# A change to a kernel

A Trainium2 kernel in raw Bass. Each change is traced through the code before it is run; then its result is given, and at the end why.

## The inputs

The reference program's inputs, by name, type and shape:

~~~text
x: float32 [8, 112, 256]
ctx_1024: float32 [8, 375, 256]
condB_tau: float32 [8]
fside_BxS2_0: float32 [8, 375]
condB_pt: float32 [8]
_lenS2: int32 [8]
L0_xcond_Wq: float32 [256, 256]
L0_xcond_bq: float32 [256]
L0_xcond_Wk: float32 [256, 256]
L0_xcond_bk: float32 [256]
L0_xcond_Wv: float32 [256, 256]
L0_xcond_bv: float32 [256]
L0_xcond_Wo: float32 [256, 256]
L0_xcond_bo: float32 [256]
L0_ffn_w1: float32 [1024, 256]
L0_ffn_conv_w: float32 [1024, 1, 3]
L0_ffn_conv_b: float32 [1024]
L0_ffn_w2: float32 [256, 1024]
L1_xcond_W_a: float32 [256, 256]
L1_xcond_W_c: float32 [256, 512]
L1_ffn_W1: float32 [8, 256, 1024]
L1_ffn_b1: float32 [8, 1024]
L1_ffn_W2: float32 [8, 1024, 256]
L1_ffn_b2: float32 [8, 256]
L1_ffn_Wr: float32 [256, 8]
L1_ffn_br: float32 [8]
~~~

## The kernel

This version passes the check below. Parts that the changes do not touch are left out, as marked.

~~~python
import concourse.bass as bass
from concourse import mybir
from contextlib import ExitStack, nullcontext
def pixart_block(nc, A, out):
    fp32 = mybir.dt.float32
    bf16 = mybir.dt.bfloat16
    i32 = mybir.dt.int32
    ALU = mybir.AluOpType
    ACT = mybir.ActivationFunctionType
    X = mybir.AxisListType.X
    B, T, D = A["x"].shape
    L = A["ctx_1024"].shape[1]
    NH, DK = 16, 16
    KT = 3
    LT = L // KT
    DC = D // 128
    HM = NH // DC
    HG = 4
    NG = NH // HG
    F0 = A["w1T"].shape[1] // DC
    M0 = F0 // 128
    NE, _, F1 = A["L1_ffn_W1"].shape
    M1 = F1 // 128
    FB = F1 + D
# ... lines 25 to 27 left out
    TERMS = [(0, 0), (0, 1), (0, 2), (1, 0), (1, 1), (2, 0)]
    KS = 16 * len(TERMS)
    KD = KS + 3
    KX = KD + 3
# ... lines 32 to 35 left out
    with ctx:
        def sb(name, shape, dt=fp32):
            return ctx.enter_context(nc.sbuf_tensor(name, shape, dt))
        def sem(name):
            return ctx.enter_context(nc.semaphore(name))
        def dram(name, shape, dt=fp32):
            return nc.dram_tensor(name, shape, dt).ap()
        d_k = [dram(f"d_k{i}", [DC, 3, 128, L], bf16) for i in range(2)]
        d_q = [dram(f"d_q{i}", [DC, 3, 128, T], bf16) for i in range(2)]
        d_nm = [dram(f"d_nm{i}", [3 * NH, T], bf16) for i in range(2)]
        d_delta = dram("d_delta", [B, 3, L], bf16)
        d_mask = dram("d_mask", [B, 3 * L])
        d_x3 = dram("d_x3", [B, T, D])
        d_xn3 = dram("d_xn3", [B, T, D])
        d_eb = dram("d_eb", [3, NE, FB], bf16)
        XW = 2 * D + 2
        d_xs = dram("d_xs", [NB * 128, XW])
        EW = DC * F1 + M1 * D
        W = sb("W", [128, NE, EW])
        late = W[:, :, :].rearrange("p e n -> p (e n)")
        LATE0 = 3 * EW
        taken = [LATE0]
        def carve(words):
            a = taken[0]
# ... lines 60 to 67 stand in the diff
        kr = carve(DC * L).rearrange("p (m l) -> p m l", m=DC)
        kt3 = carve(3 * DC * L // 2).bitcast(bf16).rearrange("p (m t l) -> p m t l", t=3, m=DC)
        nat_f = [W[:, 2, i * 2048:(i + 1) * 2048] for i in range(2)]
        qw_a = [W[:, 1, i * 2048:(i + 1) * 2048] for i in range(2)]
        eb3 = W[0:NE, 0, 2048:2048 + 3 * FB // 2].bitcast(bf16).rearrange("e (t f) -> e t f", t=3)
        WqT = sb("WqT", [128, DC, DC, 128])
        WkT = sb("WkT", [128, DC, DC, 128])
        WvT = sb("WvT", [128, DC, D])
        WoT = sb("WoT", [128, DC, D])
        WcT = sb("WcT", [128, 2 * DC, D])
        Wa = sb("Wa", [128, DC, D])
        w1T = sb("w1T", [128, DC, F0], bf16)
        w2T = sb("w2T", [128, M0, D], bf16)
        C_ID, C_BQ, C_BK, C_BV, C_CW, C_CB, C_WR, C_TAU, C_BO, C_BR, C_END = CONST_COLS
        consts = sb("consts", [128, C_END])
        idf = consts[:, C_ID:C_BQ]
        bq = consts[:, C_BQ:C_BK]
        bk = consts[:, C_BK:C_BV]
# ... lines 86 to 91 left out
        br_b = consts[0:T, C_BR:C_END]
        bk4 = sb("bk4", [128, DC])
        idb = sb("idb", [128, 128], bf16)
        onesf = sb("onesf", [128, 128])
        onesb = sb("onesb", [128, 128], bf16)
# ... lines 97 to 105 stand in the diff
        hold = sb("hold", [128, HOLD])
        used = [0]
        def hb(rows, *dims, dt=fp32):
            n = 1
            for d in dims:
                n *= d
            words = n if dt == fp32 else (n + 1) // 2
            a = used[0]
            used[0] += words
            assert used[0] <= HOLD, used[0]
            v = hold[0:rows, a:a + words]
# ... lines 117 to 131 left out
        on = hb(T, D)
# ... lines 133 to 139 left out
        for n in range(4):
            cxT[(B + n) % 4] = hb(128, DC, L)
        FREE = used[0] - DC * L
        cx_t = hb(LT, KT, D)
        x2 = hb(T, D)
        zero = hb(128, D + 1)
# ... lines 146 to 151 stand in the diff
        xn2T = hb(128, DC, T)
        tT = hb(128, DC, T)
        cT = hb(128, DC, T)
        thx = hb(T, D)
        scr = hb(T, L)
        big = W[:, NE - 1, :]
# ... lines 158 to 163 left out
        used[0] = 0
        xall = hb(T, B, XW)
        w8 = hb(T, B, NE)
        thr, cmp1 = (hb(128, NE, NB - NE + 1) for _ in range(2))
# ... lines 168 to 171 left out
        assert used[0] <= FREE
# ... lines 173 to 177 left out
        oh, m_d3, m_e3, base = (hb(T, B, NE) for _ in range(4))
# ... lines 179 to 181 left out
        nblk, bs = (hb(128, NE) for _ in range(2))
# ... lines 183 to 188 left out
        ebt = w2T[0:3 * NE, :, :].rearrange("p m d -> p (m d)")[:, 0:FB]
        lgall = sb("lgall", [T, B, NE])
        mx = sb("mx", [T, NH])
        rs = sb("rs", [T, NH])
        nr = sb("nr", [T, NH])
        nm = sb("nm", [T, 3, NH], bf16)
        nmT = sb("nmT", [3 * NH, T], bf16)
# ... lines 196 to 220 left out
        wscl_made = sem("wscl_made")
        win_loaded = sem("win_loaded")
        mask_written = sem("mask_written")
# ... lines 224 to 227 left out
        delta_made = sem("delta_made")
        bk4_made = sem("bk4_made")
# ... lines 230 to 232 left out
        const_loaded = sem("const_loaded")
# ... lines 234 to 242 left out
        eb_loaded = sem("eb_loaded")
# ... lines 244 to 257 left out
        idents = sem("idents")
        iota_made = sem("iota_made")
        k_evac = sem("k_evac")
        k_ps = sem("k_ps")
        k_written = sem("k_written")
        kh_made = sem("kh_made")
# ... lines 264 to 269 stand in the diff
        m_e = sem("m_e")
        m_iota = sem("m_iota")
        m_oh = sem("m_oh")
        m_slots = sem("m_slots")
        msk_loaded = sem("msk_loaded")
# ... lines 275 to 289 left out
        prep_loaded = sem("prep_loaded")
# ... lines 291 to 309 left out
        filled = sem("filled")
# ... lines 311 to 346 left out
        ln_rstd = [sem(f"ln_rstd{i}") for i in range(4)]
# ... lines 348 to 358 left out
        def _(sp):
            def rows(b):
# ... lines 361 to 364 left out
                sp.dma_start(x0[b % 2][:, :], A["x"][b]).then_inc(x_loaded, 16)
            @batch
            def p_ctx(b):
# ... lines 368 to 370 left out
                sp.dma_start(cxT[b % 4][:, :, :], A["ctxT"][b]).then_inc(cxT_loaded[b % 4], 16)
            @batch
            def p_rows(b):
                if b > 0:
                    rows(b)
            @batch
            def p_stackk(b):
# ... lines 378 to 385 stand in the diff
                for lo, n in ((0, 3), (48, 2), (80, 1)):
                    sp.dma_start(kst[b % 2][lo:lo + 16 * n].rearrange("p (m h) l -> p m (h l)", m=DC), src[0:16 * n]).then_inc(kst_loaded, 16)
                sp.dma_start(kst[b % 2][KS:KD], d_delta[b].unsqueeze(1).to_broadcast([3, NH, L])).then_inc(kst_loaded, 16)
            @batch
            def p_stackq(b):
# ... lines 391 to 394 left out
                for r, (tq, _) in enumerate(TERMS):
                    sp.dma_start(qst[b % 2][16 * r:16 * r + 16].rearrange("p (m h) l -> p m (h l)", m=DC),
                         src[16 * tq:16 * tq + 16]).then_inc(qst_loaded, 16)
            @batch
            def a_stack(b):
# ... lines 400 to 402 left out
                sp.dma_start(qst[b % 2][KD:KX].rearrange("p h t -> p (h t)"), d_nm[b % 2].rearrange("(t h) n -> t (h n)", t=3)).then_inc(nm_loaded, 16)
            @batch
            def u_cx(b):
                if b >= 1:
                    sp.wait_ge(c_ps, b)
                sp.dma_start(cx_t[:, :, :], A["ctx_1024"][b].rearrange("(k p) d -> p k d", p=LT)).then_inc(cxt_loaded, 16)
            @batch
            def u_mask(b):
                if b == 0:
                    sp.wait_ge(mask_written, 16)
# ... lines 413 to 426 left out
            def w_mask(b):
                if b == 0:
                    sp.wait_ge(gauss_made, 1)
                    sp.dma_start(d_mask, prep8[:, 3:6, :].rearrange("b k l -> b (k l)")).then_inc(mask_written, 16)
            @batch
            def w_eb(b):
                if b == 0:
# ... lines 434 to 440 stand in the diff
            rows(0)
            p_ctx(0)
            sp.dma_start(WkT[:, :, :, :], A["WkT"]).then_inc(wk_loaded, 16)
# ... lines 444 to 455 stand in the diff
                if i >= 3:
                    p_ctx(i + 1)
                w_eb(i)
                p_rows(i + 2)
                u_mask(i - 1)
# ... lines 461 to 468 stand in the diff
            sp.dma_start(ebt, d_eb.rearrange("t e f -> (t e) f")).then_inc(ebt_loaded, 16)
            sp.wait_ge(x3_stored, 16 * (B - 1))
            sp.wait_ge(xn3_stored, 16 * (B - 1))
            sp.dma_start(xall[:, 0:B - 1, 0:D], d_xn3[0:B - 1].rearrange("b t d -> t b d")).then_inc(mx_loaded, 16)
            sp.dma_start(xall[:, 0:B - 1, D:2 * D], d_x3[0:B - 1].rearrange("b t d -> t b d")).then_inc(mx_loaded, 16)
# ... lines 474 to 487 left out
        def _(pe):
# ... lines 489 to 494 left out
            def w_sum(b):
                if b == 0:
                    pe.wait_ge(ones_made, 1)
                    pe.wait_ge(wsum_made, 2)
                    mm(pU[:, 0:2], onesf[:, :], wsum[:, :], True, True).then_inc(prep_ps, 1)
            @batch
            def w_bo(b):
                if b == 0:
                    pe.wait_ge(wlate_loaded, 16 * 3)
                    for k in range(DC):
                        last = mm(pU[0:T, 0:D], bv[:, k:k + 1].to_broadcast([128, T]), WoT[:, k, :], k == 0, k == DC - 1)
                    last.then_inc(prep_ps, 1)
            @batch
            def p_cxT(b):
                if b == 0:
                    pe.wait_ge(const_loaded, 16)
# ... lines 511 to 515 left out
                for k in range(DC):
                    last = tr(pAB[:, k, 384:384 + T], xn0[:, 128 * k:128 * k + 128], idf)
                last.then_inc(xn0T_ps, 1)
            @batch
            def p_k(b):
# ... lines 521 to 524 left out
                for m in range(DC):
                    for k in range(DC):
                        last = mm(pAB[:, m, 0:L], WkT[:, k, m, :], cxT[b % 4][:, k, :], k == 0, k == DC - 1)
# ... lines 528 to 537 left out
                last.then_inc(v_ps, 1)
                for m in range(DC):
                    for k in range(DC):
                        last = mm(pAB[:, 1, D + T * m:D + T * m + T], WqT[:, k, m, :], xn0T[:, k, :], k == 0, k == DC - 1)
                last.then_inc(q_ps, 1)
# ... lines 543 to 548 stand in the diff
                    pe.wait_ge(exp_done, KT * NG * b - 2 + h)
                if h >= 3:
                    pe.wait_ge(mx_done, NH * b + h - 2)
                mm(pS[h % 3][0:T, 0:L], qst[b % 2][0:KD, h, :], kst[b % 2][0:KD, h, :], True, True).then_inc(s_ps, 1)
            @batch
            def a_max(b):
# ... lines 555 to 557 left out
                tr(pOb[0:3 * NH, 0:T], nm[:, :, :].rearrange("p t h -> p (t h)"), idb).then_inc(nmT_ps, 1)
            @batch
            def a_scoresT(b, g):
                if g == 0:
                    pe.wait_ge(nm_loaded, 16 * (b + 1))
                for t in range(KT):
# ... lines 564 to 566 left out
                    for j in range(HG):
                        last = mm(pS[n % 3][0:LT, T * j:T * j + T], kst[b % 2][0:KX, HG * g + j, LT * t:LT * t + LT],
                                  qst[b % 2][0:KX, HG * g + j, :], True, True)
# ... lines 570 to 582 left out
            def t_oT(b):
# ... lines 584 to 586 left out
                for g in range(NG):
                    last = tr(pC[0:T, 128 * g:128 * g + 128], osb[:, T * g:T * g + T], idf)
                last.then_inc(oT_ps, 1)
            @batch
            def t_onT(b):
                pe.wait_ge(on_ready, b + 1)
                for k in range(DC):
                    last = tr(pC[:, T * k:T * k + T], on[:, 128 * k:128 * k + 128], idf)
# ... lines 595 to 602 left out
            def t_xqT(b):
                pe.wait_ge(xq_ready, b + 1)
                for k in range(DC):
                    tr(pCb[:, T * k:T * k + T], xq[:, 128 * k:128 * k + 128], idb)
# ... lines 607 to 620 left out
            def t_amcT(b):
                pe.wait_ge(amc_ready, b + 1)
                tr(pC[0:T, 0:128], amc[:, :], idf).then_inc(amcT_ps, 1)
# ... lines 624 to 634 left out
            def u_xn2T(b):
# ... lines 636 to 640 left out
                for k in range(DC):
                    last = tr(pU[:, T * k:T * k + T], xm[:, 128 * k:128 * k + 128], idf)
# ... lines 643 to 651 left out
            def u_sc(b):
                pe.wait_ge(t_sb, b + 1)
                for k in range(DC):
                    last = mm(pU[0:T, 0:L], tT[:, k, :], cxT[b % 4][:, k, :], k == 0, k == DC - 1)
                last.then_inc(sc_ps, 1)
            @batch
            def u_alT(b):
                pe.wait_ge(al_ready, b + 1)
                for t in range(KT):
                    last = tr(pU[0:LT, T * t:T * t + T], al[:, LT * t:LT * t + LT], idf)
# ... lines 662 to 678 left out
            def u_router(b):
                pe.wait_ge(xn3_ready, b + 1)
                pe.wait_ge(thx_ready, b + 1)
                for k in range(DC):
                    last = tr(pU[:, T * k:T * k + T], xm[:, 128 * k:128 * k + 128], idf)
# ... lines 684 to 688 left out
            for i in range(-1, B + 3):
# ... lines 690 to 697 left out
                u_sc(i - 3)
                a_scores(i - 1, 0)
                t_onT(i - 2)
                a_scores(i - 1, 1)
                a_scores(i - 1, 2)
# ... lines 703 to 710 stand in the diff
                a_scores(i - 1, 8)
                t_xqT(i - 2)
                u_alT(i - 3)
                a_scores(i - 1, 9)
                a_scores(i - 1, 10)
                t_h(i - 2, 0)
                for n in range(11, 14):
                    a_scores(i - 1, n)
                t_h(i - 2, 1)
# ... lines 720 to 732 left out
            pe.wait_ge(filled, 1)
# ... lines 734 to 743 left out
            def e_xT(j):
# ... lines 745 to 747 left out
                for k in range(DC):
                    last = tr(pC[:, 128 * k:128 * k + 128], xsb[:, j % 4, 128 * k:128 * k + 128], idf)
# ... lines 750 to 761 left out
            def e_hT(j):
                for n in range(2):
# ... lines 764 to 766 left out
                    for f in range(M1 // 2):
                        g = n * M1 // 2 + f
                        last = tr(pAB[:, n, 128 * f:128 * f + 128], hx[:, j % 2, 128 * g:128 * g + 128], idf)
                    last.then_inc(hT_ps, 1)
            def e_down(j):
# ... lines 772 to 774 left out
                mm(pO[:, 0:D], selx[:, j, :], ebt[:, F1:FB], True, False)
# ... lines 776 to 799 left out
        def _(act):
            def copy(dst, src):
                return act.activation(dst, src, ACT.Copy)
            def load_expert(e):
                act.dma_start(W[:, e, 0:DC * F1].rearrange("p (k f) -> p k f", k=DC),
                              A["L1_ffn_W1"][e].rearrange("(k p) f -> p k f", p=128)).then_inc(w_loaded, 16)
                act.dma_start(W[:, e, DC * F1:EW].rearrange("p (m d) -> p m d", m=M1),
                              A["L1_ffn_W2"][e].rearrange("(m p) d -> p m d", p=128)).then_inc(w_loaded, 16)
            act.dma_start(consts[:, :], A["consts"]).then_inc(const_loaded, 16)
            for i, (n, cols) in enumerate((("L1_ffn_b1", slice(0, F1)), ("L1_ffn_b2", slice(F1, FB)))):
                act.dma_start(ebn[:, cols], A[n]).then_inc(eb_loaded, 16)
            act.dma_start(WqT[:, :, :, :], A["WqT"]).then_inc(wqv_loaded, 16)
            act.dma_start(WvT[:, :, :], A["WvT"]).then_inc(wqv_loaded, 16)
            act.dma_start(WoT[:, :, :], A["WoT"]).then_inc(wlate_loaded, 16)
            act.dma_start(WcT[:, :, :], A["WcT"]).then_inc(wlate_loaded, 16)
            act.dma_start(Wa[:, :, :], A["L1_xcond_W_a"].rearrange("(m p) d -> p m d", p=128)).then_inc(wlate_loaded, 16)
            @batch
            def w_gauss(b):
                if b == 0:
                    act.wait_ge(mask_made, 1)
                    act.activation(prep8[:, 5, :], prep8[:, 2, :], ACT.Exp, scale=-1.0 / 128.0).then_inc(gauss_made, 1)
            @batch
            def w_cast(b, n):
                if b == 0:
                    act.wait_ge(qclip, n + 1)
                    dst = (w1T[:, :, :].rearrange("p k f -> p (k f)"), w2T[:, :, :].rearrange("p m d -> p (m d)"))[n]
                    act.activation(dst, qw_a[n], ACT.Copy, bias=-MAGIC).then_inc(quant, 1)
# ... lines 827 to 852 left out
            def p_kf(b):
                if b == 0:
                    act.wait_ge(bk4_made, 1)
# ... lines 856 to 858 left out
                for m in range(DC):
                    last = act.activation(kf[:, m, :], pAB[:, m, 0:L], ACT.Identity, bias=bk4[:, m:m + 1], scale=0.25)
# ... lines 861 to 866 left out
            def p_km(b):
                act.wait_ge(kr_made, b + 1)
                copy(kt3[:, :, 1, :], kr).then_inc(km_made, 1)
            @batch
            def p_v(b):
# ... lines 872 to 878 stand in the diff
                    last = copy(vaug[b % 2][0:LT, t, :, 0:DK],
                                pAB[0:LT, t // 2, (t % 2) * D:(t % 2) * D + D].rearrange("p (h c) -> p h c", c=DK))
                last.then_inc(v_evac, 1)
            @batch
            def p_qh(b):
# ... lines 884 to 970 left out
                act.activation(thx[:, :], pU[0:T, 0:D], ACT.Tanh).then_inc(thx_ready, 1)
            @batch
            def u_router(b):
                act.wait_ge(xn3T_ps, b + 1)
                copy(cT[:, :, :], pU[:, 0:DC * T].rearrange("p (k t) -> p k t", k=DC)).then_inc(xn3T_sb, 1)
            for i in range(-1, B + 3):
                t_osb(i - 2)
                w_cast(i - 1, 0)
                u_t(i - 3)
                t_onT(i - 2)
                w_last(i - 3)
                w_cast(i - 1, 1)
                w_early(i - 2)
                w_late(i - 2)
                p_cxT(i)
                u_e(i - 3)
                p_kf(i)
# ... lines 988 to 994 stand in the diff
                t_tanh(i - 2, 0)
                t_tanh(i - 2, 1)
                u_thx(i - 3)
                a_exp(i - 1, 0)
                a_exp(i - 1, 1)
                p_v(i)
# ... lines 1001 to 1006 stand in the diff
            act.wait_ge(m_d, 1)
            act.activation(m_e3, m_d3, ACT.Exp).then_inc(m_e, 1)
            act.wait_ge(sel_ready, 1)
            total = blocks(act)
# ... lines 1011 to 1019 left out
        def _(pool):
# ... lines 1021 to 1024 left out
            pool.iota(prep8[:, 1, :], [[1, L]], base=0, channel_multiplier=0, allow_small_or_imprecise_dtypes=True)\
                .then_inc(iota_made, 1)
            pool.wait_ge(ones_made, 1)
            pool.affine_select(out=tri, in_=tri, compare_op=ALU.is_gt, fill=0.0, base=0,
                               pattern=[[1, T]], channel_multiplier=-1).then_inc(filled, 1)
# ... lines 1030 to 1048 stand in the diff
                    if n == 0:
                        pool.wait_ge(eb_loaded, 32)
                        pool.tensor_copy(eb3[:, 0, :], ebn).then_inc(eb_step, 1)
                    if n == 1:
                        pool.wait_ge(eb_step, 1)
                        pool.tensor_tensor(ebn, ebn, eb3[:, 0, :], ALU.subtract).then_inc(eb_step, 1)
                    if n == 2:
                        pool.wait_ge(eb_step, 2)
                        pool.tensor_copy(eb3[:, 1, :], ebn).then_inc(eb_step, 1)
                    if n == 3:
                        pool.wait_ge(eb_step, 3)
                        pool.tensor_tensor(eb3[:, 2, :], ebn, eb3[:, 1, :], ALU.subtract).then_inc(eb_made, 1)
            @batch
            def rstd_of(b, which):
                pool.wait_ge(ln_in[which], b + 1)
                pool.tensor_tensor(rstd[:, which:which + 1], ve[:, which:which + 1], expo[0:T, :], ALU.pow)\
                    .then_inc(ln_rstd[which], 1)
            @batch
            def p_kr(b):
# ... lines 1068 to 1070 left out
                pool.tensor_tensor(kr, kf, kt3[:, :, 0, :], ALU.subtract).then_inc(kr_made, 1)
            @batch
            def p_kl(b):
                pool.wait_ge(km_made, b + 1)
                pool.tensor_tensor(kt3[:, :, 2, :], kr, kt3[:, :, 1, :], ALU.subtract).then_inc(kt3_ready, 1)
            @batch
            def p_qr(b):
# ... lines 1078 to 1080 left out
                pool.tensor_tensor(qr[:, :, :], qf[:, :, :], qt3[:, :, 0, :], ALU.subtract).then_inc(qr_made, 1)
            @batch
            def p_ql(b):
                pool.wait_ge(qm_made, b + 1)
                pool.tensor_tensor(qt3[:, :, 2, :], qr[:, :, :], qt3[:, :, 1, :], ALU.subtract).then_inc(qt3_ready, 1)
# ... lines 1086 to 1094 left out
            def u_x3(b):
                if b == 0:
                    pool.wait_ge(zeroed, 16)
                pool.wait_ge(thx_ready, b + 1)
                if b >= 1:
                    pool.wait_ge(x3_stored, 16 * b)
                pool.tensor_tensor(x3, x2[:, :], thx[:, :], ALU.add).then_inc(x3_ready, 1)
            for i in range(-1, B + 3):
                u_x3(i - 3)
                w_fill(i, 2)
                w_fill(i, 3)
                rstd_of(i - 3, 3)
                p_qr(i)
                rstd_of(i + 1, 0)
                p_ql(i)
                rstd_of(i - 2, 2)
# ... lines 1111 to 1117 stand in the diff
            pool.wait_ge(x2_ready, B)
            pool.iota(w8, [[0, B], [-1, NE]], base=NE, channel_multiplier=0, allow_small_or_imprecise_dtypes=True)
            pool.iota(thr, [[0, NE], [128, NB - NE + 1]], base=0, channel_multiplier=0, allow_small_or_imprecise_dtypes=True)
            pool.iota(jix, [[1, NB], [0, NE - 1]], base=0, channel_multiplier=0, allow_small_or_imprecise_dtypes=True)
            pool.iota(earlier, [[1, NE], [-1, NE]], base=0, channel_multiplier=0, allow_small_or_imprecise_dtypes=True)
            pool.iota(ecol, [[0, 1]], base=0, channel_multiplier=1, allow_small_or_imprecise_dtypes=True)
            pool.iota(xall[:, :, XW - 1], [[-T, B]], base=NT, channel_multiplier=-1, allow_small_or_imprecise_dtypes=True)\
                .then_inc(m_iota, 1)
# ... lines 1126 to 1142 left out
        def _(dve):
            steps = [0]
            def step(ins):
                steps[0] += 1
                ins.then_inc(dve_step, 1)
                dve.wait_ge(dve_step, steps[0])
            def tt(o, a, b, op):
                return dve.tensor_tensor(o, a, b, op)
            def ts(o, a, s1, s2, op0, op1):
                return dve.tensor_scalar(o, a, s1, s2, op0, op1)
            dve.wait_ge(prep_loaded, 16)
            step(ts(prep8[:, 2, :], prep8[:, 0, :], 0.25, None, ALU.mult, ALU.bypass))
            step(dve.tensor_copy(prepb[:, 0, :], prep8[:, 2, :]))
            step(tt(prep8[:, 2, :], prep8[:, 2, :], prepb[:, 0, :], ALU.subtract))
            step(dve.tensor_copy(prepb[:, 1, :], prep8[:, 2, :]))
            tt(prepb[:, 2, :], prep8[:, 2, :], prepb[:, 1, :], ALU.subtract).then_inc(delta_made, 1)
            dve.wait_ge(const_loaded, 16)
            dve.tensor_copy(idb[:, :], idf).then_inc(idents, 1)
            ts(bk4[:, :], bk, 0.25, None, ALU.mult, ALU.bypass).then_inc(bk4_made, 1)
            @batch
            def w_mask(b):
                if b == 0:
                    dve.wait_ge(win_loaded, 32)
                    dve.wait_ge(iota_made, 1)
                    dve.wait_ge(delta_made, 1)
                    step(dve.tensor_copy(prepc[:, 1:2], prepi[:, :]))
                    step(ts(prepc[:, 2:3], prepc[:, 0:1], 16.0, 0.0, ALU.subtract, ALU.max))
                    step(ts(prepc[:, 3:4], prepc[:, 0:1], 16.0, prepc[:, 1:2], ALU.add, ALU.min))
                    step(ts(prep8[:, 3, :], prep8[:, 1, :], prepc[:, 2:3], None, ALU.is_ge, ALU.bypass))
                    step(dve.scalar_tensor_tensor(prep8[:, 3, :], prep8[:, 1, :], prepc[:, 3:4], prep8[:, 3, :], ALU.is_le, ALU.mult))
                    step(ts(prep8[:, 4, :], prep8[:, 3, :], 1.0, 1e9, ALU.subtract, ALU.mult))
                    step(ts(prep8[:, 2, :], prep8[:, 1, :], prepc[:, 0:1], None, ALU.subtract, ALU.bypass))
                    tt(prep8[:, 2, :], prep8[:, 2, :], prep8[:, 2, :], ALU.mult).then_inc(mask_made, 1)
            @batch
            def w_sum(b, i):
                if b == 0 and i < 2:
                    dve.wait_ge(f_loaded, 32)
                    dve.tensor_reduce(wsum[:, i:i + 1], nat_f[i], X, ALU.add, apply_absolute_value=True).then_inc(wsum_made, 1)
                if b == 0 and i == 2:
                    dve.wait_ge(prep_ps, 1)
                    step(ts(wscl[:, 0, :], pU[:, 0:2], 1.0 / (F0 * D), 1e-5, ALU.mult, ALU.max))
                    dve.reciprocal(wscl[:, 1, :], wscl[:, 0, :]).then_inc(wscl_made, 1)
            @batch
            def w_bo(b):
                if b == 0:
                    dve.wait_ge(prep_ps, 2)
                    tt(bo_b[:, :], bo_b[:, :], pU[0:T, 0:D], ALU.add).then_inc(bo_made, 1)
            @batch
            def w_quant(b, i, part):
                if b == 0:
                    if part == 0:
                        dve.wait_ge(wscl_made, 1)
                        step(ts(qw_a[i], nat_f[i], wscl[:, 1, i:i + 1], MAGIC, ALU.mult, ALU.add))
                    if part == 1:
                        ts(qw_a[i], qw_a[i], MAGIC + 1.0, MAGIC - 1.0, ALU.min, ALU.max).then_inc(qclip, 1)
            def ln_stats(x, which):
                step(dve.bn_stats(bst[:, which, :], x))
                step(dve.bn_aggr(mv[:, which, :], bst[:, which, :]))
                ts(ve[:, which:which + 1], mv[:, which, 1:2], EPS, None, ALU.add, ALU.bypass).then_inc(ln_in[which], 1)
            def ln(x, which, b, o):
                dve.wait_ge(ln_rstd[which], b + 1)
                return ts(o, x, mv[:, which, 0:1], rstd[:, which:which + 1], ALU.subtract, ALU.mult)
# ... lines 1205 to 1214 left out
            def p_q(b):
# ... lines 1216 to 1218 left out
                for m in range(DC):
                    last = ts(qf[:, m, :], pAB[:, 1, D + T * m:D + T * m + T], bq[:, m:m + 1], tau[:, b:b + 1],
                              ALU.add, ALU.mult)
                last.then_inc(q_evac, 1)
            @batch
            def a_max(b, h):
                dve.wait_ge(s_ps, NH * b + h + 1)
                dve.tensor_reduce(mx[:, h:h + 1], pS[h % 3][0:T, 0:L], X, ALU.max).then_inc(mx_done, 1)
            @batch
            def a_neg(b):
                dve.wait_ge(mx_done, NH * (b + 1))
                if b >= 1:
                    dve.wait_ge(nmT_ps, b)
                step(ts(nm[:, 0, :], mx[:, :], -1.0, None, ALU.mult, ALU.bypass))
                step(dve.scalar_tensor_tensor(nr[:, :], mx[:, :], -1.0, nm[:, 0, :], ALU.mult, ALU.subtract))
                step(dve.tensor_copy(nm[:, 1, :], nr[:, :]))
                tt(nm[:, 2, :], nr[:, :], nm[:, 1, :], ALU.subtract).then_inc(nm_ready, 1)
            @batch
            def a_nmT(b):
# ... lines 1238 to 1240 left out
                dve.tensor_copy(nmT[:, :], pOb[0:3 * NH, 0:T]).then_inc(nmT_sb, 1)
            @batch
            @batch
            def t_norm(b):
                dve.wait_ge(oT_ps, b + 1)
                heads = pC[0:T, :].rearrange("t (h c) -> t h c", h=NH)
# ... lines 1247 to 1250 left out
                tt(on[:, :].rearrange("t (h d) -> t h d", h=NH), heads[:, :, 0:DK],
                   rs[:, :].unsqueeze(2).to_broadcast([T, NH, DK]), ALU.mult).then_inc(on_ready, 1)
            def quant_scale(am, c0, half, w, b):
                step(ts(tiny[:, c0 + 2:c0 + 3], am, half, 1e-5, ALU.mult, ALU.max))
                step(dve.reciprocal(tiny[:, c0 + 3:c0 + 4], tiny[:, c0 + 2:c0 + 3]))
                ts(tiny[:, c0:c0 + 1], tiny[:, c0 + 3:c0 + 4], QMAX * half, None, ALU.mult, ALU.bypass)
                step(ts(tiny[:, c0 + 1:c0 + 2], tiny[:, c0 + 2:c0 + 3], 1.0 / QMAX, wscl[0:T, 0, w:w + 1], ALU.mult, ALU.mult))
            @batch
            def t_x1(b):
                dve.wait_ge(oproj_ps, b + 1)
                dve.wait_ge(x0b_ready, b + 1)
                tt(x1[:, :], pC[0:T, 0:D], x0b[b % 2][:, :], ALU.add).then_inc(x1_done, 1)
# ... lines 1263 to 1265 left out
            def t_xq(b):
# ... lines 1267 to 1272 left out
                step(ts(xn[:, :], xn[:, :], tiny[:, 0:1], MAGIC, ALU.mult, ALU.add))
                ts(xq[:, :], xn[:, :], MAGIC, QMAX, ALU.subtract, ALU.min)
                if b >= 1:
                    dve.wait_ge(dg2_ps, b)
                ts(dg[:, :], idf[0:T, 0:T], tiny[:, 1:2], None, ALU.mult, ALU.bypass).then_inc(xq_ready, 1)
            @batch
            def t_h(b, half):
# ... lines 1280 to 1284 left out
                tt(hs[:, m0:m0 + M0 // 2, 1:1 + T], pC[:, 0:M0 // 2 * T].rearrange("p (m t) -> p m t", t=T),
                   stB[:, :].unsqueeze(1).to_broadcast([128, M0 // 2, T]), ALU.mult).then_inc(h_evac, 1)
            @batch
            def t_conv(b, half):
# ... lines 1289 to 1291 left out
                for m in ms:
                    last = dve.scalar_tensor_tensor(yc[:, m, :], hs[:, m, 0:T], cw[:, m, 0:1], yc[:, m, :],
                                                    ALU.mult, ALU.add)
                step(last)
                for m in ms:
                    last = dve.scalar_tensor_tensor(yc[:, m, :], hs[:, m, 2:2 + T], cw[:, m, 2:3], yc[:, m, :],
                                                    ALU.mult, ALU.add)
                last.then_inc(y_ready, 1)
            @batch
            def t_silu(b, half):
                dve.wait_ge(th_ready, 2 * b + half + 1)
                ms = slice(half * M0 // 2, (half + 1) * M0 // 2)
                dve.scalar_tensor_tensor(th[:, ms, :], th[:, ms, :], 1.0, yc[:, ms, :], ALU.add, ALU.mult).then_inc(g_made, 1)
# ... lines 1305 to 1312 left out
            def t_q2(b):
# ... lines 1314 to 1316 left out
                ts(dg[:, :], idf[0:T, 0:T], tiny[:, 10:11], None, ALU.mult, ALU.bypass).then_inc(dg2_ready, 1)
            @batch
            def t_hq(b):
# ... lines 1320 to 1322 left out
                step(tt(th, th, pC[:, 128:128 + T].unsqueeze(1).to_broadcast([128, M0, T]), ALU.mult))
                ts(hq, th, MAGIC, MAGIC, ALU.add, ALU.subtract).then_inc(hq_ready, 1)
            @batch
            def t_x2(b):
# ... lines 1327 to 1329 left out
                dve.scalar_tensor_tensor(x2[:, :], pC[0:T, 0:D], tiny[:, 11:12], x1[:, :], ALU.mult, ALU.add)\
# ... lines 1331 to 1342 left out
            def u_sc(b):
# ... lines 1344 to 1347 left out
                step(tt(scr, pU[0:T, 0:L], msk[:, 0, :], ALU.mult))
                step(tt(scr, scr, msk[:, 1, :], ALU.add))
                step(dve.tensor_reduce(tiny[:, 6:7], scr, X, ALU.max))
                ts(tiny[:, 8:9], tiny[:, 6:7], -1.0, None, ALU.mult, ALU.bypass).then_inc(sc_done, 1)
            @batch
            def u_al(b):
# ... lines 1354 to 1357 left out
                dve.scalar_tensor_tensor(al[:, :], al[:, :], tiny[:, 7:8], msk[:, 2, :], ALU.mult, ALU.mult)\
# ... lines 1359 to 1367 left out
            def u_lg(b):
                dve.wait_ge(r_ps, b + 1)
                tt(lgall[:, b, :], pU[0:T, 256:256 + NE], br_b[:, :], ALU.add).then_inc(lg_ready, 1)
            for i in range(-1, B + 3):
                t_x2(i - 3)
                u_stats(i - 3)
                u_ln(i - 3)
                t_norm(i - 2)
                u_sc(i - 3)
                for n in range(0, 3):
                    a_max(i - 1, n)
# ... lines 1379 to 1399 stand in the diff
                t_h(i - 2, 1)
                a_nmT(i - 1)
                t_conv(i - 2, 0)
                t_conv(i - 2, 1)
                t_silu(i - 2, 0)
                p_q(i)
                t_silu(i - 2, 1)
                t_amax(i - 2)
                u_stats3(i - 3)
                t_q2(i - 2)
                p_stats(i + 1)
# ... lines 1411 to 1417 stand in the diff
            step(ts(erow, ecol, float(NE), -float(NE), ALU.is_ge, ALU.mult))
            step(tt(erow, ecol, erow, ALU.add))
            step(ts(ecol, ecol, 2.0 * NE, -float(NE), ALU.is_ge, ALU.mult))
            step(tt(erow, ecol, erow, ALU.add))
# ... lines 1422 to 1425 left out
            step(tt(oh, lgall[:, :, :], bc(m_g[:, 0, :]), ALU.is_equal))
            step(tt(oh, oh, w8, ALU.mult))
            step(dve.tensor_reduce(m_g[:, 1, :], oh, X, ALU.max))
            step(tt(oh, oh, bc(m_g[:, 1, :]), ALU.is_equal))
            dve.tensor_copy(ohb, oh).then_inc(m_oh, 1)
            tt(m_d3, lgall[:, :, :], bc(m_g[:, 0, :]), ALU.subtract).then_inc(m_d, 1)
            dve.wait_ge(cnt_ps, 1)
            step(tt(cmp1, pC[:, B * NE:B * NE + NE].unsqueeze(2).to_broadcast([128, NE, NB - NE + 1]), thr, ALU.is_gt))
            step(dve.tensor_reduce(nblk, cmp1, X, ALU.add))
            step(tt(cmp3, earlier, nblk.unsqueeze(1).to_broadcast([128, NE, NE]), ALU.mult))
            step(dve.tensor_reduce(bs, cmp3, X, ALU.add))
            step(dve.scalar_tensor_tensor(base, bs[0:T, :].unsqueeze(1).to_broadcast([T, B, NE]), 128.0,
                                          pC[0:T, 0:B * NE].rearrange("p (b e) -> p b e", e=NE), ALU.mult, ALU.add))
            step(tt(base, base, oh, ALU.mult))
# ... lines 1440 to 1444 left out
            step(tt(cmp2, jix, bs[:, 1:NE].unsqueeze(1).to_broadcast([128, NB, NE - 1]), ALU.is_ge))
            tt(ebj[:, NB:NB + 1], bs[:, NE - 1:NE], nblk[:, NE - 1:NE], ALU.add)
            step(dve.tensor_reduce(ebj[:, 0:NB], cmp2, X, ALU.add))
            dve.tensor_copy(ebi[:, :], ebj[0:1, :])
            step(ts(sel, ebj[0:3 * NE, 0:NB], erow, None, ALU.is_equal, ALU.bypass))
# ... lines 1450 to 1455 left out
            def e_tokens(j):
                dve.wait_ge(xs_loaded[j % 4], 16 * (j // 4 + 1))
                step(ts(rid[:, j % 4:j % 4 + 1], xsb[:, j % 4, XW - 1:XW], -1.0, float(NT), ALU.mult, ALU.add))
# ... lines 1459 to 1466 left out
            def e_y(j):
# ... lines 1468 to 1470 left out
                dve.scalar_tensor_tensor(ysb[:, j % 2, :], pO[:, 0:D], xsb[:, j % 4, XW - 2:XW - 1], xsb[:, j % 4, D:2 * D],
                                         ALU.mult, ALU.add).then_inc(y_sb, 1)
# ... lines 1473 to 1486 left out
def kernel(**inputs):
    import numpy as _np
# ... lines 1489 to 1493 left out
    for name in _INS:
        a = _np.ascontiguousarray(inputs[name])
        arrays[f"in_{name}"] = a
        aps[name] = nc.dram_tensor(f"in_{name}", a.shape, _mybir.dt.from_np(a.dtype), kind="ExternalInput").ap()
    f = {n: _np.asarray(a) for n, a in inputs.items()}
# ... lines 1499 to 1502 left out
    cols = [_np.eye(128, dtype=_np.float32), chunks(heads(f["L0_xcond_bq"])), chunks(heads(f["L0_xcond_bk"])),
            chunks(f["L0_xcond_bv"].reshape(-1, 1)), chunks(f["L0_ffn_conv_w"].reshape(1024, 3)),
            chunks(f["L0_ffn_conv_b"].reshape(-1, 1)), chunks(f["L1_ffn_Wr"]), _np.tile(f["condB_tau"], (128, 1)),
            _np.tile(f["L0_xcond_bo"], (128, 1)), _np.tile(f["L1_ffn_br"], (128, 1))]
    laid = {"consts": _np.concatenate([c.reshape(128, -1) for c in cols], axis=1),
            "WqT": chunks(heads(f["L0_xcond_Wq"]).T).reshape(128, 2, 2, 128),
            "WkT": chunks(heads(f["L0_xcond_Wk"]).T).reshape(128, 2, 2, 128),
# ... lines 1510 to 1515 stand in the diff
        aps[name] = nc.dram_tensor(f"in_{name}", a.shape, _mybir.dt.from_np(a.dtype), kind="ExternalInput").ap()
    out = nc.dram_tensor("out_x", inputs["x"].shape, _mybir.dt.float32, kind="ExternalOutput").ap()
    pixart_block(nc, aps, out)
    r = _run(nc, [arrays], core_ids=[0])
    return r.results[0]["out_x"]
~~~

## The check

Each version is built for the chip and then run in the instruction-level simulator with its race detector on. The run must end, and the outputs must be finite and agree with the reference within bounds. A version can fail by a data race, a semaphore race, a deadlock, NaN or inf, wrong values, a read of memory that it has not written, or a refusal by the build. The simulator fills memory that was never written with NaN and refuses most reads of bytes that still belong to an earlier tile. The race detector takes semaphore waits and drains, with what follows from them, as order. Queue order serves between TensorE's matmuls and transposes, except in the row-tile case below; on another engine it does not order a compute instruction's write after an earlier compute instruction's read, whatever the distance. It also counts as data races, when nothing orders them, two engines on one PSUM bank and 32-partition quadrant, reads included; two matmuls from different row tiles of one tiling mode into one bank and quadrant; and two Pool instructions in which different Q7 cores both read or both write the same 16 partitions, the cores being counted from each operand's start partition. A wait on an engine's compute instruction covers its earlier compute instructions. Most reads of SBUF or PSUM bytes last written under another tensor's name are refused, padding included.

## Change 1, to the kernel above

~~~diff
--- before.py
+++ after.py
@@ -60,8 +60,10 @@
             taken[0] += words
             assert taken[0] <= (NE - 1) * EW
             return late[:, a:a + words]
-        kst = [carve(NH * L // 2).bitcast(bf16).rearrange("p (h l) -> p h l", h=NH) for _ in range(2)]
-        qst = [carve(NH * T // 2).bitcast(bf16).rearrange("p (h t) -> p h t", h=NH) for _ in range(2)]
+        kst32 = [carve(NH * L // 2) for _ in range(2)]
+        qst32 = [carve(NH * T // 2) for _ in range(2)]
+        kst = [t.bitcast(bf16).rearrange("p (h l) -> p h l", h=NH) for t in kst32]
+        qst = [t.bitcast(bf16).rearrange("p (h t) -> p h t", h=NH) for t in qst32]
         pexp = [carve(KT * HG * T).rearrange("p (k n) -> p k n", k=KT) for _ in range(2)]
         vaug = [carve(KT * NH * 32).rearrange("p (k h c) -> p k h c", k=KT, h=NH) for _ in range(2)]
         kf = carve(DC * L).rearrange("p (m l) -> p m l", m=DC)
@@ -97,9 +99,6 @@
         expo = sb("expo", [128, 1])
         wsum = sb("wsum", [128, 2])
         wscl = sb("wscl", [128, 2, 2])
-        spare = kst[1][0:B].rearrange("p h l -> p (h l)")
-        prep8 = spare[:, 0:12 * L].bitcast(fp32).rearrange("p (k l) -> p k l", k=6)
-        prepb = spare[:, 12 * L:15 * L].rearrange("p (k l) -> p k l", k=3)
         prepi = sb("prepi", [B, 1], i32)
         prepc = sb("prepc", [B, 5])
         HOLD = 12752
@@ -146,6 +145,9 @@
         x3 = zero[0:T, 0:D]
         xm = hb(T, D)
         ebn = hold[0:NE, used[0]:used[0] + FB]
+        spare = hold[0:B, used[0]:used[0] + 8 * L]
+        prep8 = spare[:, 0:6 * L].rearrange("p (k l) -> p k l", k=6)
+        prepb = spare[:, 6 * L:8 * L].bitcast(bf16)[:, 0:3 * L].rearrange("p (k l) -> p k l", k=3)
         msk = hb(T, 3, L)
         al = hb(T, L)
         alT = hb(LT, KT, T)
@@ -264,6 +266,7 @@
         km_made = sem("km_made")
         kr_made = sem("kr_made")
         kst_loaded = sem("kst_loaded")
+        ones_loaded = sem("ones_loaded")
         kt3_ready = sem("kt3_ready")
         lg_ready = sem("lg_ready")
         m_d = sem("m_d")
@@ -378,8 +381,6 @@
                 sp.wait_ge(kt3_ready, b + 1)
                 sp.dma_start(d_k[b % 2].rearrange("m t p l -> p (m t) l"), kt3.rearrange("p m t l -> p (m t) l")).then_inc(k_written, 16)
                 sp.wait_ge(k_written, 16 * (b + 1))
-                if b == 1:
-                    sp.wait_ge(mask_written, 16)
                 if b >= 2:
                     sp.wait_ge(st_ps, 12 * (b - 1))
                 src = d_k[b % 2].rearrange("m t (d h) l -> (t d) m (h l)", h=HM)
@@ -434,7 +435,7 @@
                     sp.wait_ge(eb_made, 1)
                     sp.dma_start(d_eb.rearrange("t e f -> e t f"), eb3).then_inc(eb_written, 16)
                     sp.wait_ge(eb_written, 16)
-                    sp.wait_ge(filled, 4)
+                    sp.wait_ge(filled, 3)
                     n = NB * XW // (D + 1)
                     sp.dma_start(d_xs.rearrange("(p j) w -> p (j w)", p=128).rearrange("p (n w) -> p n w", n=n),
                                  zero.unsqueeze(1).to_broadcast([128, n, D + 1])).then_inc(zeroed, 16)
@@ -444,12 +445,14 @@
             sp.dma_start(prep8[:, 0, :], A["fside_BxS2_0"]).then_inc(prep_loaded, 16)
             sp.dma_start(prepc[:, 0:1], A["condB_pt"].unsqueeze(1)).then_inc(win_loaded, 16)
             sp.dma_start(prepi[:, :], A["_lenS2"].unsqueeze(1)).then_inc(win_loaded, 16)
+            for i in range(2):
+                sp.dma_start(kst32[i][KD:KX], A["ones"][:, 0:NH * L // 2]).then_inc(ones_loaded, 16)
+                sp.dma_start(qst32[i][KS:KD], A["ones"][:, 0:NH * T // 2]).then_inc(ones_loaded, 16)
             for i, n in enumerate(("w1T", "w2T")):
                 sp.dma_start(nat_f[i], A[n]).then_inc(f_loaded, 16)
             sp.wait_ge(delta_made, 1)
             sp.dma_start(d_delta, prepb[:, :, :]).then_inc(delta_written, 16)
             sp.wait_ge(delta_written, 16)
-            sp.wait_ge(filled, 2)
             for i in range(-1, B + 3):
                 if i < 2:
                     p_ctx(i + 2)
@@ -461,8 +464,8 @@
                 a_stack(i)
                 p_stackk(i + 1)
                 u_store(i - 2)
-                w_mask(i + 1)
                 p_stackq(i + 1)
+                w_mask(i)
                 u_cx(i - 1)
             sp.wait_ge(x2_ready, B)
             sp.wait_ge(eb_written, 16)
@@ -543,6 +546,8 @@
             @batch
             def a_scores(b, h):
                 if h == 0:
+                    if b == 0:
+                        pe.wait_ge(ones_loaded, 64)
                     pe.wait_ge(kst_loaded, 64 * (b + 1))
                     pe.wait_ge(qst_loaded, 96 * (b + 1))
                 if b >= 1 and h < 3:
@@ -703,8 +708,8 @@
                 t_oproj(i - 2)
                 p_k(i)
                 a_scores(i - 1, 3)
+                w_sum(i - 1)
                 w_bo(i - 1)
-                w_sum(i)
                 for n in range(4, 8):
                     a_scores(i - 1, n)
                 p_vq(i)
@@ -872,7 +877,7 @@
                 act.wait_ge(q_ps, b + 1)
                 act.wait_ge(q_evac, b + 1)
                 if b == 0:
-                    act.wait_ge(filled, 3)
+                    act.wait_ge(filled, 2)
                 if b >= 2:
                     act.wait_ge(pv_ps, NG * (b - 1))
                 for t in range(KT):
@@ -988,7 +993,6 @@
                 p_km(i)
                 t_xqT(i - 2)
                 u_alT(i - 3)
-                w_gauss(i)
                 t_center(i - 2, 0)
                 t_center(i - 2, 1)
                 u_c(i - 3)
@@ -1001,6 +1005,7 @@
                 p_qh(i)
                 u_router(i - 3)
                 p_qm(i)
+                w_gauss(i)
                 a_exp(i - 1, 2)
                 a_exp(i - 1, 3)
                 u_xn2T(i - 2)
@@ -1030,19 +1035,14 @@
             @batch
             def w_fill(b, n):
                 if b == 0:
-                    pool.wait_ge(filled, n)
-                    if n == 1:
-                        pool.wait_ge(ln_rstd[0], 1)
-                        for i in range(2):
-                            pool.memset(kst[i][96:128, :, :], 1.0)
-                            last = pool.memset(qst[i][96:128, :, :], 1.0)
+                    pool.wait_ge(filled, n - 1)
                     if n == 2:
                         for i in range(2):
                             last = pool.memset(vaug[i][:, :, :, :], 1.0)
                     if n == 3:
                         last = pool.memset(zero, 0.0)
                     last.then_inc(filled, 1)
-                    pool.wait_ge(filled, n + 1)
+                    pool.wait_ge(filled, n)
             @batch
             def w_eb(b, n):
                 if b == 0:
@@ -1111,7 +1111,6 @@
                 rstd_of(i - 1, 1)
                 for n in range(0, 4):
                     w_eb(i, n)
-                w_fill(i + 1, 1)
                 p_kr(i + 1)
                 p_kl(i + 1)
                 p_x0b(i)
@@ -1379,21 +1378,20 @@
                 t_x1(i - 2)
                 for n in range(3, 6):
                     a_max(i - 1, n)
-                for n in range(0, 3):
-                    w_sum(i, n)
-                w_mask(i)
                 t_xq(i - 2)
+                w_sum(i - 1, 2)
                 w_bo(i - 1)
-                w_quant(i, 0, 0)
+                w_quant(i - 1, 0, 0)
+                w_quant(i - 1, 0, 1)
                 u_al(i - 3)
                 for n in range(6, 10):
                     a_max(i - 1, n)
-                w_quant(i, 0, 1)
                 a_max(i - 1, 10)
                 t_h(i - 2, 0)
                 for n in range(11, 14):
                     a_max(i - 1, n)
-                w_quant(i, 1, 0)
+                w_quant(i - 1, 1, 0)
+                w_quant(i - 1, 1, 1)
                 a_max(i - 1, 14)
                 a_max(i - 1, 15)
                 a_neg(i - 1)
@@ -1411,7 +1409,9 @@
                 u_ln3(i - 3)
                 t_hq(i - 2)
                 p_ln(i + 1)
-                w_quant(i, 1, 1)
+                w_mask(i)
+                w_sum(i, 0)
+                w_sum(i, 1)
                 u_lg(i - 3)
             dve.wait_ge(m_iota, 1)
             step(ts(earlier, earlier, 0.0, None, ALU.is_gt, ALU.bypass))
@@ -1510,6 +1510,7 @@
             "WvT": chunks(f["L0_xcond_Wv"].T), "WoT": chunks(f["L0_xcond_Wo"].T), "WcT": chunks(f["L1_xcond_W_c"].T),
             "w1T": chunks(f["L0_ffn_w1"].T).reshape(128, -1), "w2T": chunks(f["L0_ffn_w2"].T).reshape(128, -1),
             "ctxT": f["ctx_1024"].transpose(0, 2, 1).reshape(8, 2, 128, 375).transpose(0, 2, 1, 3)}
+    laid["ones"] = _np.full((3, 3000), 0x3F803F80, _np.uint32).view(_np.float32)
     for name, a in laid.items():
         a = _np.ascontiguousarray(a)
         arrays[f"in_{name}"] = a
~~~

### Trace

1. The diff, in its order.
 - `kst32`/`qst32` name the fp32 words under `kst`/`qst` in `W`; the carve order and sizes are the same.
 - `spare`, `prep8` and `prepb` leave `kst[1]` and go to `hold[0:B, used[0]:used[0] + 8 * L]`, placed after `ebn`.
 - New semaphore `ones_loaded`.
 - `p_stackk` drops its wait on `mask_written`; `w_eb` on SP waits `filled` 3 instead of 4.
 - SP gains four DMAs of `A["ones"]` into `kst32[i][KD:KX]` and `qst32[i][KS:KD]` and loses `wait_ge(filled, 2)`; `w_mask` moves to batch slot i, after `p_stackq`.
 - PE waits `ones_loaded` 64; `w_sum` goes to i-1 ahead of `w_bo`.
 - ACT `p_v` waits `filled` 2; `w_gauss` moves after `p_qm`.
 - Pool drops fill n=1 and renumbers the rest.
 - DVE moves `w_mask` and `w_sum` 0 and 1 to the end of slot i, and `w_sum` 2 and all of `w_quant` to slot i-1.
 - Host adds `ones`, shape (3, 3000).

2. Carving and ones. `len(TERMS)` is 6, so KS = 96, KD = 99, KX = 102. Both destinations have 3 rows. L = 375 from the `ctxT` reshape, so NH * L // 2 = 3000 words, which matches the source width. 0x3F803F80 is two bf16 values of 1.0. Does anything still need rows that the old memset filled? `a_scores` reads rows 0:99: `kst` 96:99 holds delta, and `qst` 96:99 holds ones. `a_scoresT` reads 0:102: `kst` 99:102 holds ones, and `qst` 99:102 holds the `d_nm` load. Every row has a writer, and the writes cover disjoint partitions. The name is `W` in each case. Four DMAs give 64, and PE waits for 64 before its first read. This closes.

3. `filled` count. `tri` gives 1. Fill n=2 waits 1 and makes 2; n=3 waits 2 and makes 3. ACT needs `vaug`, which is level 2; SP needs `zero`, which is level 3. This closes by the renumbered waits.

4. New place of `prep8`. The relevant lines stand together:
 `xm = hb(T, D)`
 `ebn = hold[0:NE, used[0]:used[0] + FB]`
 `spare = hold[0:B, used[0]:used[0] + 8 * L]`
 Only `hb` advances `used[0]`, and `ebn` is a plain slice. Let U be `used[0]` here. Then `ebn` is rows 0..NE-1, words U..U+FB-1. `prep8[:, 0, :]` is rows 0..7, words U..U+374, and `prep8[:, 1, :]` is words U+375..U+749. Both start at partition 0 and word U, so they share bytes whatever NE and FB are. In the old code `prep8` lay in `W`, so nothing was shared.

5. Can the two contents be live together? The ACT prologue issues `act.dma_start(ebn[:, cols], A[n]).then_inc(eb_loaded, 16)` right after the `consts` load, with no wait in between. SP issues `sp.dma_start(prep8[:, 0, :], A["fside_BxS2_0"]).then_inc(prep_loaded, 16)` after `rows(0)`, `p_ctx(0)` and the `WkT` load. No wait on `eb_loaded` is printed on SP, and no wait on `prep_loaded` on ACT. The only printed wait on `eb_loaded` is Pool's `pool.wait_ge(eb_loaded, 32)` inside `w_eb(0, 0)`. That is late in Pool's slot 0, long after the prologue. The Trainium skill's DMA page states that DMAs across the 16 engines are not ordered and that only a completion semaphore orders them. Two writes to words from U on in rows from 0 on are therefore unordered.

6. Could something else order them? A chain would need ACT's `ebn` load to wait for `prep_loaded`, or SP's load to wait for `eb_loaded`. SP's first wait after the `prep8` load is `delta_made`, which comes too late. ACT's `ebn` loads precede all of its loop waits. DVE's `dve.wait_ge(prep_loaded, 16)` then reads `prep8[:, 0, :]` and writes `prep8[:, 2, :]` without waiting for `eb_loaded`, so it also races the bias load. The suspicion is a finding. If either load lands last, the other content is lost as well: `ebn` would feed wrong expert biases, or `prep8` a wrong delta.

7. Mask timing. DVE `w_mask(0)` is now at the end of slot 0. ACT `w_gauss(0)` follows `p_qm(0)`, and DVE has passed `p_q(0)` by then. DVE's `p_ln(1)` waits on Pool `rstd_of(1, 0)`, which sits after `p_qr(0)` and before `p_ql(0)`; none of the printed waits needs `gauss_made`. No cycle is seen there.

8. Quantisation order. Can ACT's unmoved casts still be met? ACT slot 1 runs `w_cast(0, 0)` and `w_cast(0, 1)` before `p_cxT(1)` and `p_kf(1)`. They wait for `qclip` 1 and 2. DVE now makes `qclip` 2 in slot 1 by `w_quant(i - 1, 1, 1)`, after `a_max(0, 13)`, which waits `s_ps` 14. PE issues `a_scores(0, 13)` in slot 1 only after `p_vq(1)`. The v result shares `pAB` with `p_k(1)`'s output, which ACT's `p_kf(1)` must read first. The wait for it lies in the left-out lines of `p_vq`. If it is there, as reuse of `pAB` requires, this is a cycle: ACT waits DVE, DVE waits PE, PE waits ACT. The old code made both `qclip` counts in slot 0.

9. PE and DVE order on `prep_ps`: PE makes 1 by `w_sum(0)` and 2 by `w_bo(0)`, both in slot 1. DVE consumes 1 then 2 in slot 1. The counts agree.

10. Weighing. Step 5 rests on printed lines alone and takes effect in the prologue, before slot -1: two unordered DMA writes into the same words of `hold`. Step 8 is a likely hang, but it comes in slot 1, after the prologue accesses have been made, and its closing wait is left out. The overlap is met first, on every schedule. The forecast is a data race between the `ebn` load on ACT's queue and the `prep8` load on SP's queue, or the DVE work on `prep8`.

Verdict before the run: it fails with a data race (chance of passing: 3 in 100).

### Result

The version failed with a data race.

~~~text
RaceCondition: Single-core race (core 0)
WRITE(hold) without proper synchronization with prior op WRITE(hold) which is Pool instruction #10, but this WRITE is only synchronized with Pool instructions through #4. The current op is SDMA packets on HWDGE queue of Activation (qActDynamicHW) engines 0,1,2,3,4,5,6,7 (#1 on engine 0).
Prior Instruction I-5336 :  PL Iota out=[dt.float32@hold_set+8992:[[12752, 8], [1, 375]]] pattern=[[1, 375]] base=0 channel_multiplier=0  update:S[iota_made]++1
Current Instruction I-4337 : ACT DMACopy out=[dt.float32@hold_set+8617:[[12752, 8], [1, 1024]]] in=[dt.float32@in_L1_ffn_b1_set:[[1024, 8], [1, 1024]]] queue=qActDynamicHW mode=Copy oob_is_err=True cce_op=AluOpType.bypass single_packet=False ant_dge_precooked=True  update:S[eb_loaded]+=16
~~~

## Trying a fix

Steps 4 and 5 found it: `ebn` and `spare` both start at word 8617, and the Pool Iota at 8992 is `prep8[:, 1, :]`. `spare` must start past `ebn`. Also mended: step 8's cycle, and `w_bo`, which overwrites `pU` before DVE reads the sums.

~~~diff
--- before.py
+++ after.py
@@ -146,7 +146,7 @@
         xm = hb(T, D)
         ebn = hold[0:NE, used[0]:used[0] + FB]
-        spare = hold[0:B, used[0]:used[0] + 8 * L]
+        spare = hold[0:B, used[0] + FB:used[0] + FB + 6 * L + (3 * L + 1) // 2]
         prep8 = spare[:, 0:6 * L].rearrange("p (k l) -> p k l", k=6)
-        prepb = spare[:, 6 * L:8 * L].bitcast(bf16)[:, 0:3 * L].rearrange("p (k l) -> p k l", k=3)
+        prepb = spare[:, 6 * L:6 * L + (3 * L + 1) // 2].bitcast(bf16)[:, 0:3 * L].rearrange("p (k l) -> p k l", k=3)
         msk = hb(T, 3, L)
         al = hb(T, L)
@@ -505,4 +505,5 @@
                 if b == 0:
                     pe.wait_ge(wlate_loaded, 16 * 3)
+                    pe.wait_ge(wscl_made, 1)
                     for k in range(DC):
                         last = mm(pU[0:T, 0:D], bv[:, k:k + 1].to_broadcast([128, T]), WoT[:, k, :], k == 0, k == DC - 1)
@@ -710,7 +711,7 @@
                 a_scores(i - 1, 3)
                 w_sum(i - 1)
-                w_bo(i - 1)
                 for n in range(4, 8):
                     a_scores(i - 1, n)
+                w_bo(i - 1)
                 p_vq(i)
                 a_scores(i - 1, 8)
@@ -981,9 +982,9 @@
             for i in range(-1, B + 3):
                 t_osb(i - 2)
-                w_cast(i - 1, 0)
+                w_cast(i - 2, 0)
                 u_t(i - 3)
                 t_onT(i - 2)
                 w_last(i - 3)
-                w_cast(i - 1, 1)
+                w_cast(i - 2, 1)
                 w_early(i - 2)
                 w_late(i - 2)
~~~

With FB = 1280, `spare` takes words 9897 to 12709, inside HOLD = 12752, and misses `ebn`. Casts in slot 2 follow DVE's `qclip` of slot 1 and still precede `t_h(0, 0)`. PE's `w_bo` waits for `wscl_made` only after `a_scores(0, 7)`, so DVE can pass `a_max(0, 5)`. The main risk is a left-out user of the words near the end of `hold`, or a left-out wait on `quant` in slot 1. Chance of passing: 77 in 100.

The patched version passed the check.

The run confirms that `spare` past `ebn` ends the race; it was not run on a chip. The patch cures the fault. "`spare` must start past `ebn`" is too strong: disjoint words suffice. Step 8's cycle was a guess at left-out lines. Neither extra mend was tested alone; they put the casts a slot later and `w_bo` behind `a_scores(0, 7)`.

## Why change 1 failed

Two writes to the same bytes by a DMA and an engine need an order between them, from a wait or an explicit drain, or what follows from them; the rule comes from the message and the check's text. The write that step 5 did not name is the Pool `iota` into `prep8[:, 1, :]`: ACT issues its load in the prologue with no printed wait on `iota_made`.

Before the change `prep8` lay in `kst[1]`, inside `W`, so the same `ebn` line met nothing there.

A wait on `iota_made` in front of the bias load would not cure it: the load would then overwrite the index row, which `w_mask` still reads at the end of slot 0.

A chip would be harmed: whichever write lands last destroys bias values or the index row.

The trace in hindsight. The forecast was right. Step 4 decided it. Steps 5 and 10 named the SP load or DVE work as partner and missed the Pool `iota`; the cause is the same.

Step 7's "none of the printed waits needs `gauss_made`" is false if it is read as all printed waits: SP's `w_mask` has `sp.wait_ge(gauss_made, 1)`. It holds for the printed waits of the DVE and Pool chain that the step follows.

Step 9's counts hold but miss a doubt: in the failing version no printed wait keeps PE's `w_bo` write to `pU` behind DVE's read of `pU[:, 0:2]` (not run on its own). The patched version adds that wait.

Step 8 rested on left-out lines of `p_vq`. The runs do not settle that hang, since the patched version moves the casts as well. The result settles step 6's doubt about another ordering for the `iota` and the bias load.

To carry over. When scratch moves into a bump-allocated buffer, check whether any other slice there is taken without advancing the counter. Where two views share words, list every reader and writer of both, on-chip generators such as `iota` included. Sharing is sound only if every use of one content is ordered before the first write of the other.
